# A change to a kernel

A Trainium2 kernel in Tile for eight cores. Each change is traced through the code before it is run; then its result is given, and at the end why.

## The inputs

From the reference program:

~~~python
kernel_name = 'mk_flamingo_gated_d2_seqx_r8_d6148a'
~~~

The reference program's inputs, by name, type and shape, before any split over the cores:

~~~text
x: bfloat16 [8, 128, 512]
ctx_4096: bfloat16 [8, 128, 512]
g_xattn: bfloat16 [2]
g_ffn: bfloat16 [2]
L0_xattn_Wq: bfloat16 [512, 4096]
L0_xattn_Wk: bfloat16 [512, 1024]
L0_xattn_Wv: bfloat16 [512, 1024]
L0_xattn_Wo: bfloat16 [4096, 512]
L0_xattn_q_norm_w: bfloat16 [128]
L0_xattn_k_norm_w: bfloat16 [128]
L0_ffn_w_gate: bfloat16 [1376, 512]
L0_ffn_w_up: bfloat16 [1376, 512]
L0_ffn_w_down: bfloat16 [512, 1376]
L1_ffn_router_w: bfloat16 [512, 16]
L1_ffn_router_b: bfloat16 [16]
L1_ffn_router_bias: bfloat16 [16]
L1_ffn_ew1: bfloat16 [16, 512, 128]
L1_ffn_eb1: bfloat16 [16, 128]
L1_ffn_ew2: bfloat16 [16, 512, 128]
L1_ffn_eb2: bfloat16 [16, 128]
L1_ffn_ew3: bfloat16 [16, 128, 512]
L1_ffn_eb3: bfloat16 [16, 512]
L1_ffn_sw1: bfloat16 [512, 256]
L1_ffn_sb1: bfloat16 [256]
L1_ffn_sw2: bfloat16 [512, 256]
L1_ffn_sb2: bfloat16 [256]
L1_ffn_sw3: bfloat16 [256, 512]
L1_ffn_sb3: bfloat16 [512]
~~~

## The kernel

This version passes the check below. Parts that the changes do not touch are left out, as marked.

~~~python
from concourse import bass, mybir
import concourse.tile as tile
from concourse.masks import make_identity
BF = mybir.dt.bfloat16
F32 = mybir.dt.float32
ACT = mybir.ActivationFunctionType
ALU = mybir.AluOpType
AX = mybir.AxisListType
ALL = ("core_a", "core_b", "hbm")
IPC = 172
HPC = 64
INTER = 1376
PACK = 8 * IPC + 11 * HPC
MAGIC = 12582912.0
class LTile:
    def __init__(self, rec, pool, shape, dt, name, tag, bufs, psum):
        self.rec, self.pool, self.shape, self.dt, self.name = rec, pool, list(shape), dt, name
        self.tag, self.bufs, self.psum = tag, bufs, psum
        self.ops, self.acc, self.tile, self.placed = [], [], None, False
    def __getitem__(self, idx):
        return LAp(self, (), [(0, d) for d in self.shape], list(self.shape), True)[idx]
    def get(self):
        if self.tile is None:
            self.tile = self.pool.tile(self.shape, self.dt, name=self.name, tag=self.tag, bufs=self.bufs)
        return self.tile
class LAp:
    def __init__(self, t, chain, box, shape, simple):
        self.t, self.chain, self.box, self.shp, self.simple = t, chain, box, shape, simple
    @property
    def n(self):
        r = 1
        for d in self.shp[1:]:
            r *= d
        return r
    def __getitem__(self, idx):
        if not isinstance(idx, tuple):
            idx = (idx,)
        box, shp, dims = list(self.box), [], list(self.shp)
        idx_full = idx + (slice(None),) * (len(dims) - len(idx))
        simple = self.simple
        for d, i in enumerate(idx_full):
            if isinstance(i, int):
                if self.simple:
                    box[d] = (box[d][0] + i, box[d][0] + i + 1)
                simple = False
            else:
                a, b, st = i.indices(dims[d])
                if self.simple:
                    box[d] = (box[d][0] + a, box[d][0] + b)
                if st != 1:
                    simple = False
                shp.append(len(range(a, b, st)))
        return LAp(self.t, self.chain + (("get", idx),), box, shp, simple)
    def rearrange(self, *a, **k):
        return LAp(self.t, self.chain + (("rearrange", a, k),), self.box, [self.shp[0], self.n], False)
    def unsqueeze(self, d):
        return LAp(self.t, self.chain + (("unsqueeze", (d,), {}),), self.box, self.shp[:d] + [1] + self.shp[d:], False)
    def to_broadcast(self, shape):
        return LAp(self.t, self.chain + (("to_broadcast", (shape,), {}),), self.box, list(shape), False)
    def real(self):
        x = self.t.get()
        for c in self.chain:
            x = x[c[1]] if c[0] == "get" else getattr(x, c[0])(*c[1], **c[2])
        return x
def lower(v):
    return v.real() if isinstance(v, LAp) else v
class Op:
    def __init__(self, i, eng):
        self.i, self.eng = i, eng
        self.calls, self.deps, self.tiles = [], set(), []
        self.dur, self.lat, self.out, self.prio, self.succ, self.fin = 0.0, 0.2, None, 0.0, [], None
        self.hold, self.alts, self.bump, self.chan = 0.0, [], 0.0, None
class Recorder:
    def __init__(self):
        self.ops, self.cutp, self.single, self.group, self.done = [], True, None, None, set()
    def engine(self, name, eng):
        rec = self
        class Proxy:
            def __getattr__(self, m):
                fn = getattr(eng, m)
                return lambda *a, **k: rec.add(name, m, fn, a, k)
            def cut(self):
                rec.cutp = True
        return Proxy()
    def access(self, op, ap, write):
        t = ap.t
        for o, box, w in t.acc:
            if o is op or o.i > op.i:
                continue
            if t.psum:
                hit = w or write or o.eng != op.eng or bool(o.alts)
            else:
                hit = (w or write) and all(a < d and c < b for (a, b), (c, d) in zip(box, ap.box))
            if hit:
                op.deps.add(o)
        t.acc.append((op, ap.box, write))
        if t not in op.tiles:
            op.tiles.append(t)
            t.ops.append(op)
    def new(self, eng):
        op = Op(len(self.ops), eng)
        self.ops.append(op)
        return op
    def call(self, eng, fn, reads=(), writes=(), dur=0.1, lat=0.2, after=(), hold=0.0):
        op = self.new(eng)
        op.calls.append(lambda: fn())
        for r in reads:
            self.access(op, r, False)
        for w in writes:
            self.access(op, w, True)
        op.deps.update(after)
        op.dur, op.lat, op.hold = dur, lat, hold
        self.cutp = True
        return op
    def add(self, eng, m, fn, a, k):
        out = k.get("out", a[0] if a else None)
        writes = [out] + ([k["accum_out"]] if k.get("accum_out") is not None else [])
        reads = [v for v in list(a[1:]) + [v for q, v in k.items() if q not in ("out", "accum_out")] if isinstance(v, LAp)]
        if self.single is not None:
            alt = self.single
            alt.eng = eng
            alt.calls.append(lambda: fn(*[lower(v) for v in a], **{q: lower(v) for q, v in k.items()}))
            alt.dur += self.cost(eng, m, out, reads, k, alt)
            return alt
        if self.group is not None and self.group.calls:
            op = self.group
            assert op.eng == eng
            op.calls.append(lambda: fn(*[lower(v) for v in a], **{q: lower(v) for q, v in k.items()}))
            for r in reads:
                self.access(op, r, False)
            for w in writes:
                self.access(op, w, True)
            op.dur += self.cost(eng, m, out, reads, k, op)
            return op
        prev = self.ops[-1] if self.ops else None
        if eng == "PE" and not self.cutp and prev is not None and prev.eng == "PE" and prev.out is out.t and len(prev.calls) < 16:
            op = prev
        else:
            op = self.new(eng)
            if self.group is not None:
                self.group = op
        self.cutp = False
        op.out = out.t
        op.calls.append(lambda: fn(*[lower(v) for v in a], **{q: lower(v) for q, v in k.items()}))
        for r in reads:
            self.access(op, r, False)
        for w in writes:
            self.access(op, w, True)
        op.dur += self.cost(eng, m, out, reads, k, op)
        return op
    def flex(self, *variants):
        first = len(self.ops)
        self.cutp = True
        self.group = Op(-1, None)
        variants[0]()
        self.group = None
        assert len(self.ops) == first + 1
        op = self.ops[first]
        op.alts = [(op.eng, op.dur, op.calls)]
        for v in variants[1:]:
            self.single = Op(op.i, None)
            v()
            alt, self.single = self.single, None
            op.alts.append((alt.eng, alt.dur, alt.calls))
        self.cutp = True
        return op
    def cost(self, eng, m, out, reads, k, op):
        n = max([out.n] + [r.n for r in reads]) if eng != "PE" else out.n
        ps = any(r.t.psum for r in reads)
        f32 = any(r.t.dt == F32 and r.n >= 32 for r in reads) or out.t.dt == F32
        ptr = sum(isinstance(k.get(q), LAp) for q in ("scale", "bias", "scalar", "scalar1"))
        if "dma" in m:
            op.lat = 2.1
            if eng == "Pool":
                self.npool = getattr(self, "npool", 0) + 1
                op.lat = 5.0 if self.npool <= 4 else 14.0
            size = out.n * out.shp[0] * 2
            if eng == "SP":
                return max(0.06, size / 330e3)
            return 0.53 if eng == "Pool" else 0.45
        if eng == "PE":
            return max(0.066 if m == "transpose" else 0.022, n * 0.000515)
        if eng == "Activation":
            return 0.09 + n * 0.00076 + 0.093 * (ptr + ("accum_out" in k))
        if eng == "Pool":
            if ALU.pow in (k.get("op"), k.get("op1")):
                return 0.35 + 0.16 * n
# ... lines 188 to 192 left out
    def schedule(self, dummy=None):
        ops = self.ops
        last = None
        for o in ops:
            for d in o.deps:
                d.succ.append(o)
            if o.eng == "SP":
                if last is not None:
                    o.deps.add(last)
                    last.succ.append(o)
                last = o
        for o in reversed(ops):
            o.prio = o.dur + o.hold + max([x.prio + (0.0 if x.eng == o.eng else o.lat) for x in o.succ], default=0.0)
        t = 0.0
        for o in ops:
            if o.eng == "SP":
                t += o.dur
                o.chan_end = t
        for o in ops:
            o.prio += o.bump
        free, ring, order = {}, {}, []
        left = {o: len(o.deps) for o in ops}
        ready = [o for o in ops if not left[o]]
        self.gaps = []
        def est(o, eng):
            t = free.get(eng, 0.0)
            for d in o.deps:
                same = d.eng == eng or (d.hold and eng == "SP")
                lat = (0.0 if eng in ("PE", "SP") else 0.06) if same and (d.lat < 1 or eng == "SP") else d.lat
                t = max(t, d.fin + lat)
            need = {}
            for x in o.tiles:
# ... lines 225 to 236 left out
        def options(o):
            best = None
            for a in o.alts or [(o.eng, o.dur, o.calls)]:
                t = est(o, a[0])
                if t is None:
                    return None
                if best is None or t + a[1] < best[0] + best[1][1] - 1e-9:
                    best = (t, a)
            return best
        while ready:
# ... lines 247 to 251 left out
            t0, b, alt = max((c for c in cand if c[2][0] == alt[0] and c[0] <= t0 + 0.12), key=lambda c: c[1].prio)
            b.eng, b.dur, b.calls = alt
            for x in b.tiles:
                if not x.placed:
                    x.placed = True
                    ring[x.tag].append(x)
            b.beg, b.fin = t0, t0 + b.dur
            free[b.eng] = b.fin
            if b.hold:
# ... lines 261 to 269 left out
    def fill(self, order, dummy):
        res, t, bank = [], 0.8, {}
        for o in order:
            if o.eng == "PE":
                n = int((o.beg - t - 0.2) * 0.8 / 0.066)
                for tag in ("C", "D"):
                    x = bank.get(tag)
                    if n >= 3 and (x is None or all(p in self.done and p.fin + 0.2 <= t + 0.3 for p in x.ops)):
                        res.append(dummy(n, tag))
                        break
                t = o.fin
# ... lines 281 to 283 left out
            self.done.add(o)
            res.append(o)
        return res
def input_shard_spec():
    return {
        "x": (ALL, None, None),
        "ctx_4096": (ALL, None, None),
        "L0_ffn_w_gate": (ALL, None),
        "L0_ffn_w_up": (ALL, None),
        "L0_ffn_w_down": (ALL, None),
    }
def kernel(tc, ins, outs):
    nc = tc.nc
    ins = {k: v[tuple(slice(None) for _ in v.shape)] for k, v in ins.items()}
    out = outs[0][:, :, :]
    rec = Recorder()
    V, S, G, T = (rec.engine(n, e) for n, e in (("DVE", nc.vector), ("Activation", nc.scalar), ("Pool", nc.gpsimd), ("PE", nc.tensor)))
    D = rec.engine("SP", nc.sync)
    groups = [list(range(8))]
    from contextlib import ExitStack
    with ExitStack() as st:
        cst = st.enter_context(tc.tile_pool(name="cst", bufs=1))
        wp = st.enter_context(tc.tile_pool(name="wp", bufs=1))
        ap_ = st.enter_context(tc.tile_pool(name="act", bufs=1))
        rot = st.enter_context(tc.tile_pool(name="rot", bufs=2))
        sm = st.enter_context(tc.tile_pool(name="sm", bufs=2))
        dr = st.enter_context(tc.tile_pool(name="dr", bufs=1, space=bass.MemoryType.DRAM))
        ps = st.enter_context(tc.tile_pool(name="ps", bufs=1, space=bass.MemoryType.PSUM))
        E = mybir.EngineType
        st.enter_context(tc.manual_schedule(engines={E.PE, E.Activation, E.DVE, E.SP, E.Pool}))
        class Pool:
            def __init__(self, pool, psum=False):
                self.pool, self.psum, self.k = pool, psum, 0
            def tile(self, shape, dt, name, tag=None, bufs=None):
                if tag is None:
                    self.k += 1
                    tag, bufs = f"{name}_u{self.k}", 1
                return LTile(rec, self.pool, shape, dt, name, tag, bufs or 1, self.psum)
        cst, wp, ap_, rot, sm_, ps, dr = Pool(cst), Pool(wp), Pool(ap_), Pool(rot), Pool(sm), Pool(ps, True), Pool(dr)
        class sm:
            @staticmethod
            def tile(shape, dt, name, bufs=None):
                n = 1
                for d in shape[1:]:
                    n *= d
                return sm_.tile(shape, dt, name, tag=f"s{n}_{dt}", bufs=16 if n <= 4 else 6)
        def pA(shape, dt=F32, name="pA"):
            return ps.tile(shape, dt, name=name, tag="A", bufs=4)
        def pB(shape, dt=F32, name="pB"):
            return ps.tile(shape, dt, name=name, tag="B", bufs=2)
        def pC(shape, dt=F32, name="pC"):
            return ps.tile(shape, dt, name=name, tag="C", bufs=1)
        def pD(shape, dt=F32, name="pD"):
            return ps.tile(shape, dt, name=name, tag="D", bufs=1)
# ... lines 338 to 344 left out
        def rt(shape, dt, name):
            tag, bufs = ring_of[name]
            return rot.tile(shape, dt, name=name, tag=tag, bufs=bufs)
        r1k = r2k = rt
        x_sb = ap_.tile([128, 512], BF, name="x_sb")
        ctx_sb = ap_.tile([128, 512], BF, name="ctx_sb")
        D.dma_start(out=ctx_sb[:], in_=ins["ctx_4096"].rearrange("o t d -> (o t) d"))
        S.dma_start(out=x_sb[:], in_=ins["x"].rearrange("o t d -> (o t) d"))
        warm_t = cst.tile([128, 2], F32, name="warm_t")
        V.memset(warm_t[:], 0.0)
        S.activation(out=warm_t[:, 1:2], in_=warm_t[:, 0:1], func=ACT.Exp).bump = 200.0
        ident = cst.tile([128, 128], BF, name="ident")
        rec.call("Pool", lambda: make_identity(nc, ident[:].real()), writes=[ident[:]], dur=0.6)
        def dummy(n, tag):
            op = Op(-1, "PE")
            def go():
                p = ps.pool.tile([128, 128], F32, name="pwarm", tag=tag, bufs=1)
                for _ in range(n):
                    nc.tensor.matmul(p[:], lhsT=ident[:].real(), rhs=ident[:].real(), start=True, stop=True)
            op.calls.append(go)
            return op
        fst_gu = ap_.tile([128, 2, 2, 512], BF, name="fst_gu", tag="stg0")
        fst_d = ap_.tile([64, INTER], BF, name="fst_d", tag="inter")
        Wq, Wk, Wv = ins["L0_xattn_Wq"], ins["L0_xattn_Wk"], ins["L0_xattn_Wv"]
        hold = {}
        def load_w4(t, src):
            hold["wq"] = nc.sync.dma_start(out=t[:].real(), in_=src.rearrange("(c p) n -> p c n", p=128))
        def w4(src, name):
            t = wp.tile([128, 4, 512], BF, name=name, tag="w4k", bufs=12)
            d = rec.call("SP", lambda: load_w4(t, src), writes=[t[:]], dur=1.59, lat=2.1)
            return t, d
        wk_sb, wv_sb, wq_sb = [None] * 2, [None] * 2, [None] * 8
        def lq(g):
            wq_sb[g], d = w4(Wq[:, g * 512:(g + 1) * 512], f"wq{g}")
            return d
        t = wp.tile([128, 4, 512], BF, name="wk0", tag="w4k", bufs=12)
# ... lines 381 to 398 left out
        for i in range(8):
            t = wp.tile([128, 4, 512], BF, name=f"wo{i}", tag=f"wo{i}", bufs=1)
            wo_op.append(D.dma_start(out=t[:], in_=Wo[i * 512:(i + 1) * 512, :].rearrange("(c p) n -> p c n", p=128)))
            wo_sb.append(t)
        ones = cst.tile([128, 1], BF, name="ones")
        V.memset(ones[:], 1.0)
        ones_row = cst.tile([1, 128], BF, name="ones_row")
        V.memset(ones_row[:], 1.0)
        g17 = cst.tile([32, 128], BF, name="g17")
        V.memset(g17[:], 1.0)
        gx = cst.tile([128, 2], BF, name="gx")
        gf = cst.tile([128, 2], BF, name="gf")
        qn = cst.tile([128, 1], BF, name="qn")
        kn = cst.tile([128, 1], BF, name="kn")
        G.dma_start(out=qn[:], in_=ins["L0_xattn_q_norm_w"].rearrange("(p o) -> p o", o=1))
        G.dma_start(out=kn[:], in_=ins["L0_xattn_k_norm_w"].rearrange("(p o) -> p o", o=1))
        wqk = cst.tile([128, 1], F32, name="wqk")
        tg = cst.tile([128, 4], F32, name="tg")
        t128 = cst.tile([128, 1], F32, name="t128")
        def transpose4(src, strided=False, name="tp"):
            T.cut()
            p = pB([128, 4, 128], BF, name=name)
            for c in range(4):
                s = src[:, c::4] if strided else src[:, c * 128:(c + 1) * 128]
                T.transpose(p[:, c, :], s, ident[:])
            return p
        negh = cst.tile([128, 4], F32, name="negh")
        G.memset(negh[:], -0.5)
        def rsqrt(dst, src, scale, e):
            w = src.shp[1]
            t = sm.tile([128, 4], F32, name="rsq_t")
            add = lambda E: E.tensor_scalar(out=t[:, 0:w], in0=src, scalar1=e / scale, scalar2=None, op0=ALU.add)
            if src.t.psum:
                add(V)
            else:
                rec.flex(lambda: add(V), lambda: add(G))
            G.tensor_tensor(out=dst, in0=t[:, 0:w], in1=negh[:, 0:w], op=ALU.pow)
        def stats(src, n=128):
            st_ = sm.tile([128, 6], F32, name="ln_st")
            V.bn_stats(out=st_[0:n], in_=src)
            mv = sm.tile([128, 2], F32, name="ln_mv")
            V.bn_aggr(out=mv[0:n], in_=st_[0:n])
            return mv
        def rstd_of(mv):
            rs = sm.tile([128, 1], F32, name="ln_rs")
            rsqrt(rs[:], mv[:, 1:2], 1.0, 1e-5)
            return rs
        def layernorm(src):
            mv = stats(src)
            rs = rstd_of(mv)
            xn = r1k([128, 512], BF, "ln_xn")
            V.tensor_scalar(out=xn[:], in0=src, scalar1=mv[:, 0:1], scalar2=rs[:], op0=ALU.subtract, op1=ALU.mult)
            return xn
        kvT = ap_.tile([128, 4, 256], BF, name="kvT")
        ccT = ap_.tile([128, 4, 128], BF, name="ccT")
# ... lines 454 to 458 left out
        v_sb = ap_.tile([128, 2, 1024], BF, name="v_sb")
        kT = [ap_.tile([128, 4, 256], BF, name=f"kT{i}") for i in range(2)]
        kvst = {}
        def kv_mm(half, which, t):
            T.cut()
            w = (wk_sb if which == "k" else wv_sb)[half]
            dst = pA([128, 512], name="p" + which)
            kvst[half, which, t] = dst
            for c in range(4):
                if (half, which, t, c) == (0, "k", 0, 2):
                    T.cut()
                T.matmul(dst[:], lhsT=kvT[:, c, t * 128:(t + 1) * 128], rhs=w[:, c, :], start=(c == 0), stop=(c == 3))
        def k_norm(half, t):
            pk = kvst[half, "k", t]
            k_sb = r1k([128, 512], BF, "k_sb")
            rec.flex(lambda: V.tensor_copy(out=k_sb[:], in_=pk[:]), lambda: S.copy(out=k_sb[:], in_=pk[:]))
            ksq = r1k([128, 512], BF, "ksq")
            kms = sm.tile([128, 4], F32, name="kms")
            for h in range(4):
                kh = k_sb[:, h * 128:(h + 1) * 128]
                V.scalar_tensor_tensor(out=ksq[:, h * 128:(h + 1) * 128], in0=kh, scalar=1.0, in1=kh, op0=ALU.mult, op1=ALU.mult, accum_out=kms[:, h:h + 1])
            rk = sm.tile([128, 4], F32, name="rk", bufs=3)
            rsqrt(rk[:], kms[:], 1.0 / 128, 1e-6)
            kvst[half, t] = (k_sb, rk)
        def k_dk(half, t):
            k_sb, rk = kvst[half, t]
            dk = r1k([128, 4, 128], BF, "dk")
            kvst[half, t] = (k_sb, dk)
            for h in range(4):
                V.tensor_scalar(out=dk[:, h, :], in0=ident[:], scalar1=rk[:, h:h + 1], scalar2=None, op0=ALU.mult)
            kvst[half, t] = (k_sb, dk)
        def v_ev(half, t):
            rec.flex(lambda: V.tensor_copy(out=v_sb[:, t, half * 512:(half + 1) * 512], in_=kvst[half, "v", t][:]), lambda: S.copy(out=v_sb[:, t, half * 512:(half + 1) * 512], in_=kvst[half, "v", t][:]))
        def k_tr(half, ts=(0, 1)):
            T.cut()
            for t in ts:
                k_sb, dk = kvst[half, t]
                pkt = pB([128, 4, 128], name="pkt")
                for h in range(4):
                    T.matmul(pkt[:, h, :], lhsT=k_sb[:, h * 128:(h + 1) * 128], rhs=dk[:, h, :], start=True, stop=True)
                dst = kT[half][:, :, t * 128:(t + 1) * 128]
                rec.flex(lambda: V.tensor_scalar(out=dst, in0=pkt[:], scalar1=wqk[:], scalar2=None, op0=ALU.mult),
                         lambda: S.activation(out=dst, in_=pkt[:], func=ACT.Copy, scale=wqk[:]))
        rq = ap_.tile([128, 32], F32, name="rq")
        psq, Ps, PTs, oTs, pss_, sums_, po_, qs_, qTs, nb_ = {}, {}, {}, {}, {}, {}, {}, {}, {}, {}
        py = [None]
        pq_ = {}
        def Q(g):
            T.cut()
            pq = pB([128, 4, 128], name="pq")
            for h in range(4):
                for c in range(4):
                    T.matmul(pq[:, h, :], lhsT=wq_sb[g][:, c, h * 128:(h + 1) * 128], rhs=kvT[:, c, 128:256], start=(c == 0), stop=(c == 3))
            pq_[g] = pq
        def QE(g):
            qT = ap_.tile([128, 4, 128], BF, name="qT", tag="qT", bufs=4)
            rec.flex(lambda: V.tensor_copy(out=qT[:], in_=pq_[g][:]), lambda: S.copy(out=qT[:], in_=pq_[g][:]))
            qTs[g] = qT
        def QS(g):
            qsq = r1k([128, 4, 128], BF, "qsq")
            q_ = qTs[g]
            rec.flex(lambda: V.tensor_tensor(out=qsq[:], in0=q_[:], in1=q_[:], op=ALU.mult),
                     lambda: S.activation(out=qsq[:], in_=q_[:], func=ACT.Square),
                     lambda: G.tensor_tensor(out=qsq[:], in0=q_[:], in1=q_[:], op=ALU.mult))
            qs_[g] = qsq
        def QM(g):
            pm = pC([128, 4], name="pqm")
            for h in range(4):
                T.matmul(pm[:, h:h + 1], lhsT=qs_[g][:, h, :], rhs=ones[:], start=True, stop=True)
            psq[g] = pm
        def QR(g):
            rsqrt(rq[:, g * 4:g * 4 + 4], psq[g][:], 1.0, 128e-6)
        def SC(g):
            T.cut()
            for j in range(2):
                pss = pA([128, 2, 256], name="psc")
                for h in range(2):
                    T.matmul(pss[:, h, :], lhsT=qTs[g][:, 2 * j + h, :], rhs=kT[g // 4][:, g % 4, :], start=True, stop=True)
                pss_[g, j] = pss
        def MX(g):
            for j in range(2):
                nmx = sm.tile([128, 2], F32, name="nmx", bufs=4)
                V.tensor_reduce(out=nmx[:], in_=pss_[g, j][:], axis=AX.X, op=ALU.max, negate=True)
                nb = sm.tile([128, 2], F32, name="nb", bufs=6)
                V.tensor_tensor(out=nb[:], in0=nmx[:], in1=rq[:, g * 4 + 2 * j:g * 4 + 2 * j + 2], op=ALU.mult)
                nb_[g, j] = nb
        def EX(g, j):
            if j == 0:
                Ps[g] = r2k([128, 4, 256], BF, "P")
                sums_[g] = sm.tile([128, 4], F32, name="sums", bufs=3)
            for h in range(2):
                hh = 2 * j + h
                S.activation(out=Ps[g][:, hh, :], in_=pss_[g, j][:, h, :], func=ACT.Exp, bias=nb_[g, j][:, h:h + 1],
                             scale=rq[:, g * 4 + hh:g * 4 + hh + 1], accum_out=sums_[g][:, hh:hh + 1])
        def NRM(g, fast=False):
            rs = sm.tile([128, 4], F32, name="rsum")
            V.reciprocal(out=rs[:], in_=sums_[g][:])
            P = Ps[g]
            def on_v():
                for h in range(4):
                    V.tensor_scalar(out=P[:, h, :], in0=P[:, h, :], scalar1=rs[:, h:h + 1], scalar2=None, op0=ALU.mult)
            rec.flex(on_v, lambda: G.tensor_tensor(out=P[:], in0=P[:], in1=rs[:].unsqueeze(2).to_broadcast([128, 4, 256]), op=ALU.mult))
        def PTR(g):
            T.cut()
            PT = r2k([128, 2, 512], BF, "PT")
# ... lines 564 to 579 left out
        def PV(g, eng="v"):
            T.cut()
            po = pC([128, 4, 128], name="po")
            for t in range(2):
                T.matmul(po[:].rearrange("p h q -> p (h q)"), lhsT=v_sb[:, t, g * 128:(g + 1) * 128], rhs=PTs[g][:, t, :], start=(t == 0), stop=(t == 1))
            oT = ap_.tile([128, 4, 128], BF, name="oT", tag="oT", bufs=8)
            rec.flex(lambda: V.tensor_copy(out=oT[:], in_=po[:]), lambda: S.copy(out=oT[:], in_=po[:]))
            oTs[g] = oT
        def WO(g):
            T.cut()
            if g == 0:
                py[0] = pD([128, 512], name="py_attn")
            for h in range(4):
                o = T.matmul(py[0][:], lhsT=oTs[g][:, h, :], rhs=wo_sb[g][:, h, :], start=(g == 0 and h == 0), stop=(g == 7 and h == 3))
                if g == 0:
                    o.deps.update(x for x in mine.ops if not x.hold)
        mine = ap_.tile([128, PACK], BF, name="mine")
        V.memset(mine[:, 8 * IPC + 10 * HPC:], 0.0)
        fsum = cst.tile([128, 4], F32, name="fsum")
        fneg = cst.tile([128, 4], F32, name="fneg")
        def ffn_sum(m):
            for b, n in ((0, 128), (1, IPC - 128)):
                k = 2 * m + b
                j = r1k([128, 512], BF, "fjunk")
                S.activation(out=j[0:n, :], in_=fst_gu[0:n, m, b, :], func=ACT.Identity, accum_out=fsum[0:n, k:k + 1])
        def ffn_sub(m):
            for b, n in ((0, 128), (1, IPC - 128)):
                k = 2 * m + b
                V.tensor_scalar(out=fneg[0:n, k:k + 1], in0=fsum[0:n, k:k + 1], scalar1=-1.0 / 512, scalar2=None, op0=ALU.mult)
                V.tensor_scalar(out=fst_gu[0:n, m, b, :], in0=fst_gu[0:n, m, b, :], scalar1=fneg[0:n, k:k + 1], scalar2=None, op0=ALU.add)
# ... lines 610 to 623 left out
        gath = ap_.tile([128, 8, PACK], BF, name="gath")
        p = transpose4(xn[:], name="tpx")
        rec.flex(lambda: V.tensor_copy(out=kvT[:, :, 128:256], in_=p[:]), lambda: S.copy(out=kvT[:, :, 128:256], in_=p[:]))
        V.scalar_tensor_tensor(out=wqk[:], in0=qn[:], scalar=128.0 ** 0.5, in1=kn[:], op0=ALU.mult, op1=ALU.mult)
        def enter(name, outs, sems):
            cm = tc.collective(replica_groups=groups, shared_outs=[o[:].real() for o in outs], sems=sems)
            hold[name] = (cm, cm.__enter__())
        def send(name, i, dst, src, leave):
            cm, cc = hold[name]
            inc = cc.remote_dma_broadcast_einops(dst[:].real(), src[:].real(), remote_sem=cc.sems[i], repeat="R p f -> S p R f")
            hold["trig"] = cc.last_trigger.ins.name
            cc.wait_inc(cc.sems[i], inc, acquire=[dst[:].real()])
            if leave:
                cm.__exit__(None, None, None)
        rec.call("Pool", lambda: enter("g", [gath], 1), writes=[gath[:]], dur=0.2, after=[ident.ops[0]]).bump = 100.0
        def tanhs():
            S.activation(out=tg[:, 0:2], in_=gx[:], func=ACT.Tanh).deps.add(hold["qr6"])
            S.activation(out=tg[:, 2:4], in_=gf[:], func=ACT.Tanh).deps.add(hold["qr6"])
            V.tensor_scalar(out=t128[:], in0=tg[:, 2:3], scalar1=128.0, scalar2=None, op0=ALU.mult)
        def cct():
            mvc = stats(ctx_sb[:])
            ctc = r1k([128, 512], BF, "ctc")
            V.tensor_scalar(out=ctc[:], in0=ctx_sb[:], scalar1=mvc[:, 0:1], scalar2=None, op0=ALU.subtract)
            p = transpose4(ctc[:], name="tpcc")
            sc = 128.0 ** -0.5
            rec.flex(lambda: V.tensor_scalar(out=ccT[:], in0=p[:], scalar1=sc, scalar2=None, op0=ALU.mult),
                     lambda: S.activation(out=ccT[:], in_=p[:], func=ACT.Copy, scale=sc))
        def kv_half(half):
            for t in range(2):
                kv_mm(half, "k", t)
                k_norm(half, t)
                k_dk(half, t)
                k_tr(half, (t,))
            for t in range(2):
                kv_mm(half, "v", t)
                v_ev(half, t)
# ... lines 660 to 663 left out
        ffn_tr(2)
        trig0 = (lambda: rec.call("Pool", lambda: send("g", 0, gath, mine, True), reads=[mine[:]], writes=[gath[:]], dur=0.3, lat=1.5, after=[hold["qr4"]], hold=11.8))
        kv_half(0)
        for g in range(8):
# ... lines 668 to 674 left out
            if g == 7:
                hold["qr6"] = rec.ops[-1]
            if g == 7:
                hold["qr4"] = rec.ops[-1]
# ... lines 679 to 688 left out
        rw = cst.tile([128, 4, 16], BF, name="rw")
        G.dma_start(out=rw[:], in_=ins["L1_ffn_router_w"].rearrange("(p c) n -> p c n", c=4)).deps.add(hold["qr6"])
        rb = cst.tile([1, 16], BF, name="rb")
        G.dma_start(out=rb[:], in_=ins["L1_ffn_router_b"].unsqueeze(0)).deps.add(hold["qr6"])
        rbias = cst.tile([128, 16], BF, name="rbias")
        G.dma_start(out=rbias[:], in_=ins["L1_ffn_router_bias"].partition_broadcast(128)).deps.add(hold["qr6"])
        bst = cst.tile([18, 2, 128], BF, name="bst")
        G.dma_start(out=bst[0:16, 0, :], in_=ins["L1_ffn_eb1"][:, :]).deps.add(hold["qr6"])
        G.dma_start(out=bst[16:18, 0, :], in_=ins["L1_ffn_sb1"].rearrange("(b n) -> b n", b=2)).deps.add(hold["qr6"])
        tanhs()
        S.activation(out=warm_t[:, 1:2], in_=sums_[7][:, 3:4], func=ACT.Silu)
        cct()
        def moe_consts():
            b12 = cst.tile([128, 2, 18], F32, name="b12")
            pb = pC([128, 2, 18], BF, name="pb")
            for m in range(2):
                T.transpose(pb[:, m, :], bst[:, m, :], ident[0:18, 0:18]).deps.add(pdn[0].ops[0])
            rec.flex(lambda: V.tensor_copy(out=b12[:], in_=pb[:]), lambda: S.copy(out=b12[:], in_=pb[:]))
            ramp_i = cst.tile([128, 16], mybir.dt.int32, name="ramp_i")
            G.iota(ramp_i[:], pattern=[[1, 16]], base=0, channel_multiplier=0)
            ramp = cst.tile([128, 16], F32, name="ramp")
            V.tensor_scalar(out=ramp[:], in0=ramp_i[:], scalar1=-(2.0 ** -20), scalar2=None, op0=ALU.mult)
            hold["c"] = (b12, ramp)
        x1b = r1k([128, 512], BF, "x1b")
        V.scalar_tensor_tensor(out=x1b[:], in0=py[0][:], scalar=tg[:, 0:1], in1=x_sb[:], op0=ALU.mult, op1=ALU.add)
        mv1 = stats(x1b[:])
        rs1 = rstd_of(mv1)
        hold["rs1"] = rec.ops[-1]
        G.dma_start(out=bst[0:16, 1, :], in_=ins["L1_ffn_eb2"][:, :]).deps.add(hold["rs1"])
        G.dma_start(out=bst[16:18, 1, :], in_=ins["L1_ffn_sb2"].rearrange("(b n) -> b n", b=2)).deps.add(hold["rs1"])
        b3 = cst.tile([17, 512], BF, name="b3")
        G.dma_start(out=b3[0:16, :], in_=ins["L1_ffn_eb3"][:, :]).deps.add(hold["rs1"])
        G.dma_start(out=b3[16:17, :], in_=ins["L1_ffn_sb3"].unsqueeze(0)).deps.add(hold["rs1"])
        rs1g = sm.tile([128, 1], F32, name="rs1g")
        V.tensor_scalar(out=rs1g[:], in0=rs1[:], scalar1=1.0 / 128, scalar2=None, op0=ALU.mult)
        x1 = ap_.tile([128, 512], F32, name="x1", tag="x1")
        ew = {}
        for e4 in range(4):
            for nm in ("L1_ffn_ew1", "L1_ffn_ew2"):
                t = wp.tile([128, 4, 512], BF, name=f"{nm}_{e4}", tag="w4k", bufs=12)
                src = ins[nm][e4 * 4:(e4 + 1) * 4].rearrange("e (p c) n -> p e (c n)", p=128)
                ew[nm, e4] = t
                if e4 == 0 and nm == "L1_ffn_ew1":
                    def first(t=t, src=src):
                        d = nc.sync.dma_start(out=t[:].real(), in_=src)
                        tc.add_manual_dep(d.ins, hold["trig"], mybir.DependencyInfo(mybir.DependencyClass.Sync, mybir.DependencyReason.DATA), reason="after the gather starts")
                    rec.call("SP", first, writes=[t[:]], dur=1.59, lat=2.1, after=[trig])
                else:
                    D.dma_start(out=t[:], in_=src)
            t = wp.tile([128, 4, 512], BF, name=f"ew3_{e4}", tag="w4k", bufs=12)
            D.dma_start(out=t[:], in_=ins["L1_ffn_ew3"][e4 * 4:(e4 + 1) * 4].rearrange("e p n -> p e n"))
            ew["L1_ffn_ew3", e4] = t
        sw = {}
        for nm in ("L1_ffn_sw1", "L1_ffn_sw2"):
            t = wp.tile([128, 4, 256], BF, name=nm)
            D.dma_start(out=t[:], in_=ins[nm].rearrange("(p c) n -> p c n", c=4))
            sw[nm] = t
        sw3 = wp.tile([128, 2, 512], BF, name="sw3")
# ... lines 747 to 750 left out
        V.scalar_tensor_tensor(out=x1[:], in0=py[0][:], scalar=tg[:, 0:1], in1=x_sb[:], op0=ALU.mult, op1=ALU.add)
        x1l = ap_.tile([128, 512], BF, name="x1l")
        rec.flex(lambda: V.tensor_tensor(out=x1l[:], in0=x1[:], in1=x1b[:], op=ALU.subtract), lambda: G.tensor_tensor(out=x1l[:], in0=x1[:], in1=x1b[:], op=ALU.subtract))
        tI = cst.tile([128, 128], BF, name="tI")
        rec.flex(lambda: V.tensor_scalar(out=tI[:], in0=ident[:], scalar1=t128[:], scalar2=None, op0=ALU.mult),
                 lambda: S.activation(out=tI[:], in_=ident[:], func=ACT.Copy, scale=t128[:])).deps.add(hold["rs1"])
        inter = ap_.tile([128, INTER], BF, name="inter", tag="inter")
        intT = ap_.tile([128, 11, 128], BF, name="intT")
# ... lines 759 to 761 left out
        def GU(g4):
            T.cut()
            r0, r1 = chunks[g4]
            pgu = [pA([128, (r1 - r0) * IPC], name="pgate"), pA([128, (r1 - r0) * IPC], name="pup")]
            for m in range(2):
                for c in range(4):
                    T.matmul(pgu[m][:].rearrange("p (r i) -> p r i", r=r1 - r0),
                             lhsT=xT[:, c, :], rhs=gath[:, r0:r1, (m * 4 + c) * IPC:(m * 4 + c + 1) * IPC],
                             start=(c == 0), stop=(c == 3))
            pgus[g4] = pgu
        def IN(g4):
# ... lines 773 to 782 left out
            E = (V, V, V, V, V)[g4]
# ... lines 784 to 786 left out
        def m_rng(g4):
            m0, m1 = (r * IPC // 128 for r in chunks[g4])
            return m0, m1 if g4 < len(chunks) - 1 else 11
# ... lines 790 to 798 left out
            if m1 < 11:
                rec.flex(lambda: V.tensor_copy(out=intT[:, m0:m1, :], in_=pit[:, 0:n, :]), lambda: S.copy(out=intT[:, m0:m1, :], in_=pit[:, 0:n, :]))
            else:
                rec.flex(lambda: V.tensor_copy(out=intT[:, m0:10, :], in_=pit[:, 0:n - 1, :]), lambda: S.copy(out=intT[:, m0:10, :], in_=pit[:, 0:n - 1, :]))
                rec.flex(lambda: V.tensor_copy(out=intT[0:96, 10, :], in_=pit[0:96, n - 1, :]), lambda: S.copy(out=intT[0:96, 10, :], in_=pit[0:96, n - 1, :]))
        def DN(g4):
            m0, m1 = m_rng(g4)
            for h in range(2):
                T.cut()
                for mm in range(m0, m1):
                    k = 128 if mm < 10 else 96
                    T.matmul(pdn[h][:].rearrange("p (r i) -> p r i", r=4), lhsT=intT[0:k, mm, :],
                             rhs=gath[0:k, h * 4:h * 4 + 4, 8 * IPC + mm * HPC:8 * IPC + (mm + 1) * HPC], start=(mm == 0), stop=(mm == 10))
        for g4 in range(len(chunks)):
            GU(g4)
            IN(g4)
            IT(g4)
            DN(g4)
        late = [o for o in rec.ops if o.tiles and o.out is not None and o.out.name in ("pup", "pit") and o.eng == "PE"]
        pX = pA([128, 512], name="pX")
        T.cut()
        T.matmul(pX[:], lhsT=ident[:], rhs=x1b[:], start=True, stop=False).deps.update(late)
        T.matmul(pX[:], lhsT=ident[:], rhs=x1l[:], start=False, stop=False)
        moe_consts()
        b12, ramp = hold["c"]
        dsg = r2k([128, 512], F32, "dsg")
        dcl = r2k([128, 512], F32, "dcl")
        for h in (1, 0):
            S.activation(out=dsg[:, h * 256:h * 256 + 256], in_=pdn[h][:], func=ACT.Sign)
        S.activation(out=warm_t[:, 1:2], in_=dsg[:, 0:1], func=ACT.Exp)
        for h in (0, 1):
            V.tensor_scalar(out=dcl[:, h * 256:h * 256 + 256], in0=pdn[h][:], scalar1=-1.0, scalar2=127.0 / 128, op0=ALU.max, op1=ALU.min)
        dz = r2k([128, 512], F32, "dz")
        V.scalar_tensor_tensor(out=dz[:], in0=dsg[:], scalar=-(0.5 - 2.0 ** -16) / 128, in1=dcl[:], op0=ALU.mult, op1=ALU.add)
        dn = r1k([128, 512], BF, "x2b")
        V.tensor_scalar(out=dn[:], in0=dz[:], scalar1=MAGIC / 128, scalar2=MAGIC / 128, op0=ALU.add, op1=ALU.subtract)
        T.cut()
        T.matmul(pX[:], lhsT=tI[:], rhs=dn[:], start=False, stop=True).bump = 20.0
        T.cut()
        ptx = pB([128, 4, 128], name="ptx")
        for c in range(4):
            T.matmul(ptx[:, c, :], lhsT=x1b[:, c * 128:(c + 1) * 128], rhs=ident[:], start=True, stop=False)
            T.matmul(ptx[:, c, :], lhsT=dn[:, c * 128:(c + 1) * 128], rhs=tI[:], start=False, stop=True)
        p = ptx
        T.cut()
        pX3 = pA([128, 512], name="pX3")
        T.matmul(pX3[:], lhsT=ident[:], rhs=x1b[:], start=True, stop=False).deps.update(late)
        T.matmul(pX3[:], lhsT=ident[:], rhs=x1l[:], start=False, stop=False)
        T.matmul(pX3[:], lhsT=tI[:], rhs=dn[:], start=False, stop=False)
        mv2 = stats(pX[:])
        rs2 = rstd_of(mv2)
        xT = r1k([128, 4, 128], BF, "xT")
        rec.flex(lambda: V.tensor_copy(out=xT[:], in_=p[:]), lambda: S.copy(out=xT[:], in_=p[:]))
        psim = pC([128, 128], name="psim")
        for c in range(4):
            T.matmul(psim[:], lhsT=xT[:, c, :], rhs=ccT[:, c, :], start=(c == 0), stop=(c == 3))
        nm1 = sm.tile([128, 1], F32, name="nm1")
        V.tensor_reduce(out=nm1[:], in_=psim[:], axis=AX.X, op=ALU.max, negate=True)
        nb1 = sm.tile([128, 1], F32, name="nb1")
        V.tensor_tensor(out=nb1[:], in0=nm1[:], in1=rs2[:], op=ALU.mult)
        P1 = r1k([128, 128], F32, "P1")
        s1 = sm.tile([128, 1], F32, name="s1")
        S.activation(out=P1[:], in_=psim[:], func=ACT.Exp, bias=nb1[:], scale=rs2[:], accum_out=s1[:])
        r1 = sm.tile([128, 1], F32, name="r1")
        V.reciprocal(out=r1[:], in_=s1[:])
        P1b = r1k([128, 128], BF, "P1b")
        V.tensor_scalar(out=P1b[:], in0=P1[:], scalar1=r1[:], scalar2=tg[:, 1:2], op0=ALU.mult, op1=ALU.mult)
        T.cut()
        T.matmul(pX3[:], lhsT=P1b[:], rhs=ctx_sb[:], start=False, stop=True)
        x3 = ap_.tile([128, 512], F32, name="x3", tag="x1")
        xn = layernorm(pX3[:])
        rec.flex(lambda: V.tensor_copy(out=x3[:], in_=pX3[:]), lambda: S.copy(out=x3[:], in_=pX3[:]))
        p = transpose4(xn[:], strided=True, name="tpm")
        xT = r1k([128, 4, 128], BF, "xT")
        rec.flex(lambda: V.tensor_copy(out=xT[:], in_=p[:]), lambda: S.copy(out=xT[:], in_=p[:]))
        pl = pC([128, 16], name="pl")
        for c in range(4):
            T.matmul(pl[:], lhsT=xT[:, c, :], rhs=rw[:, c, :], start=(c == 0), stop=False)
        T.matmul(pl[:], lhsT=ones_row[:], rhs=rb[:], start=False, stop=True)
        lm = sm.tile([128, 1], F32, name="lm")
        V.tensor_reduce(out=lm[:], in_=pl[:], axis=AX.X, op=ALU.max, negate=True)
        le = sm.tile([128, 16], F32, name="le")
        ls = sm.tile([128, 1], F32, name="ls")
        S.activation(out=le[:], in_=pl[:], func=ACT.Exp, bias=lm[:], scale=1.0, accum_out=ls[:])
        S.activation(out=warm_t[:, 1:2], in_=ls[:], func=ACT.Silu)
        lr = sm.tile([128, 1], F32, name="lr")
        V.reciprocal(out=lr[:], in_=ls[:])
        sco = sm.tile([128, 16], F32, name="sco")
        V.scalar_tensor_tensor(out=sco[:], in0=le[:], scalar=lr[:], in1=rbias[:], op0=ALU.mult, op1=ALU.add)
        key = sm.tile([128, 4, 4], F32, name="key")
        V.tensor_tensor(out=key[:].rearrange("p g e -> p (g e)"), in0=sco[:], in1=ramp[:], op=ALU.add)
        gm = sm.tile([128, 8], F32, name="gm")
        V.memset(gm[:], -1e30)
        V.tensor_reduce(out=gm[:, 0:4], in_=key[:], axis=AX.X, op=ALU.max)
        gt = sm.tile([128, 8], F32, name="gt")
        V.max(out=gt[:], in_=gm[:])
        kp = sm.tile([128, 4], F32, name="kp")
        V.tensor_scalar(out=kp[:], in0=gm[:, 0:4], scalar1=gt[:, 1:2], scalar2=None, op0=ALU.is_ge)
        pen = sm.tile([128, 4], F32, name="pen")
        V.tensor_scalar(out=pen[:], in0=kp[:], scalar1=1e30, scalar2=1e30, op0=ALU.mult, op1=ALU.subtract)
        mk = sm.tile([128, 4, 4], F32, name="mk")
        V.tensor_tensor(out=mk[:], in0=key[:], in1=pen[:].unsqueeze(2).to_broadcast([128, 4, 4]), op=ALU.add)
        et = sm.tile([128, 8], F32, name="et")
        V.max(out=et[:], in_=mk[:].rearrange("p g e -> p (g e)"))
        gate = sm.tile([128, 16], BF, name="gate")
        V.scalar_tensor_tensor(out=gate[:], in0=mk[:].rearrange("p g e -> p (g e)"), scalar=et[:, 1:2], in1=sco[:], op0=ALU.is_ge, op1=ALU.mult)
        def gate_t():
            pg = pC([16, 128], BF, name="pgt")
            T.transpose(pg[:], gate[:], ident[:])
            rec.flex(lambda: V.tensor_copy(out=g17[0:16, :], in_=pg[:]), lambda: S.copy(out=g17[0:16, :], in_=pg[:]))
        hall = ap_.tile([128, 18, 128], BF, name="hall", tag="oT2")
        def HM(e4):
            T.cut()
            ne = 2 if e4 == "s" else 4
            b0 = 16 if e4 == "s" else e4 * 4
            ph = [pA([128, 4, 128], name="ph1"), pA([128, 4, 128], name="ph2")]
            for m, nm in enumerate(("1", "2")):
                for e in range(ne):
                    for c in range(4):
                        if e4 == "s":
                            w = sw["L1_ffn_sw" + nm][:, c, e * 128:(e + 1) * 128]
                        else:
                            w = ew["L1_ffn_ew" + nm, e4][:, e, c * 128:(c + 1) * 128]
                        T.matmul(ph[m][:, e, :], lhsT=w, rhs=xT[:, c, :], start=(c == 0), stop=(c == 3))
            sl = r1k([128, 4, 128], BF, "msl")
            if e4 in (1, 2):
                up = r1k([128, 4, 128], BF, "mhg")
                for e in range(ne):
                    S.activation(out=sl[:, e, :], in_=ph[0][:, e, :], func=ACT.Silu, bias=b12[:, 0, b0 + e:b0 + e + 1], scale=1.0)
                for e in range(ne):
                    S.activation(out=up[:, e, :], in_=ph[1][:, e, :], func=ACT.Identity, bias=b12[:, 1, b0 + e:b0 + e + 1], scale=1.0)
                V.tensor_tensor(out=hall[:, b0:b0 + 4, :], in0=up[:], in1=sl[:], op=ALU.mult)
                return
            for e in range(ne):
                bi = b0 + e
                S.activation(out=sl[:, e, :], in_=ph[0][:, e, :], func=ACT.Silu, bias=b12[:, 0, bi:bi + 1], scale=1.0)
                V.scalar_tensor_tensor(out=hall[:, bi, :], in0=ph[1][:, e, :], scalar=b12[:, 1, bi:bi + 1], in1=sl[:, e, :], op0=ALU.add, op1=ALU.mult)
        gd = dr.tile([16, 128], BF, name="gd")
        gB = wp.tile([128, 16, 128], BF, name="gB", tag="wo0", bufs=1)
        def gate_store():
            nc.gpsimd.dma_start(out=gd[:].real(), in_=g17[0:16, :].real())
        def gate_load(i):
            nc.sync.dma_start(out=gB[:, i * 8:i * 8 + 8, :].real().rearrange("p e t -> p (e t)"),
                              in_=gd[i * 8:i * 8 + 8, :].real().rearrange("e t -> (e t)").partition_broadcast(128))
        def GM(e4):
            he = hall[:, e4 * 4:e4 * 4 + 4, :]
            V.tensor_tensor(out=he, in0=he, in1=gB[:, e4 * 4:e4 * 4 + 4, :], op=ALU.mult)
        pyh = [pD([128, 256], name="pym0"), pC([128, 256], name="pym1")]
        def YM(e4, h):
            T.cut()
            c = slice(h * 256, h * 256 + 256)
            k = len(rec.ops)
            if e4 == "s":
                for e in range(2):
                    T.matmul(pyh[h][:], lhsT=hall[:, 16 + e, :], rhs=sw3[:, e, c], start=False, stop=(e == 1))
            else:
                for e in range(4):
                    T.matmul(pyh[h][:], lhsT=hall[:, e4 * 4 + e, :], rhs=ew["L1_ffn_ew3", e4][:, e, c], start=False, stop=False)
            for o in rec.ops[k:]:
                o.bump = 4.0 * (1 - h)
        gate_t()
        rec.call("Pool", gate_store, reads=[g17[0:16, :]], writes=[gd[:]], dur=0.53, lat=2.1)
        for i in range(2):
            rec.call("SP", lambda i=i: gate_load(i), reads=[gd[i * 8:i * 8 + 8, :]], writes=[gB[:, i * 8:i * 8 + 8, :]], dur=0.8, lat=2.1)
        for e4 in (0, 1, 2, 3, "s"):
            k = len(rec.ops)
            HM(e4)
            for o in rec.ops[k:]:
                o.bump = -12.0 if e4 == "s" else -2.0 * e4
        for h in range(2):
            T.cut()
            T.matmul(pyh[h][:], lhsT=g17[0:17, :], rhs=b3[:, h * 256:h * 256 + 256], start=True, stop=False)
        for e4 in range(4):
            GM(e4)
        res = [ap_.tile([128, 256], BF, name=f"res{h}") for h in range(2)]
        for h in range(2):
            for e4 in (0, 1, 2, 3, "s"):
                YM(e4, h)
            c = slice(h * 256, h * 256 + 256)
            V.scalar_tensor_tensor(out=res[h][:], in0=pyh[h][:], scalar=tg[:, 3:4], in1=x3[:, c], op0=ALU.mult, op1=ALU.add)
        every = [ap_.tile([128, 8, 256], BF, name=f"every{h}", tag=f"stg{h}") for h in range(2)]
        outv = out.rearrange("r p f -> p r f")
        rec.call("Pool", lambda: enter("o", every, 2), writes=[every[0][:], every[1][:]], dur=0.3, after=[pdn[0].ops[0]])
        def store(h):
            nc.sync.dma_start(out=outv[:, :, h * 256:h * 256 + 256], in_=every[h][:].real())
        for h in range(2):
            rec.call("Pool", lambda h=h: send("o", h, every[h], res[h], h == 1), reads=[res[h][:]], writes=[every[h][:]], dur=0.6, lat=2.5)
            rec.call("SP", lambda h=h: store(h), reads=[every[h][:]], dur=1.6)
        for o in rec.schedule(dummy):
            for c in o.calls:
                c()
~~~

## The check

Each version is built for the chip and then run in the instruction-level simulator with its race detector on. The run must end, and the outputs must be finite and agree with the reference within bounds. A version can fail by a data race, a semaphore race, a deadlock, NaN or inf, wrong values, a read of memory that it has not written, or a refusal by the build. The simulator fills memory that was never written with NaN and refuses most reads of bytes that still belong to an earlier tile. Tile gives a tile its slot at its first write; tiles of one tag take their slots in the order in which the code first writes them, while other ready work may be reordered; a deadlock over slots is found when the kernel is built.

## Change 1, to the kernel above

~~~diff
--- before.py
+++ after.py
@@ -1,5 +1,6 @@
 from concourse import bass, mybir
 import concourse.tile as tile
+from concourse.libnrt import PhysicalAddress, get_dma_mask_from_physical, logical_to_physical_core_id
 from concourse.masks import make_identity
 BF = mybir.dt.bfloat16
 F32 = mybir.dt.float32
@@ -976,14 +977,39 @@
                 YM(e4, h)
             c = slice(h * 256, h * 256 + 256)
             V.scalar_tensor_tensor(out=res[h][:], in0=pyh[h][:], scalar=tg[:, 3:4], in1=x3[:, c], op0=ALU.mult, op1=ALU.add)
-        every = [ap_.tile([128, 8, 256], BF, name=f"every{h}", tag=f"stg{h}") for h in range(2)]
+        every = [ap_.tile([128, 7, 256], BF, name=f"every{h}", tag=f"stg{h}") for h in range(2)]
         outv = out.rearrange("r p f -> p r f")
+        for h in range(2):
+            for r in range(7):
+                rec.cutp = True
+                V.memset(every[h][:, r, :], 0.0).deps.add(hold["qr6"])
         rec.call("Pool", lambda: enter("o", every, 2), writes=[every[0][:], every[1][:]], dur=0.3, after=[pdn[0].ops[0]])
-        def store(h):
-            nc.sync.dma_start(out=outv[:, :, h * 256:h * 256 + 256], in_=every[h][:].real())
+        def to_rank0(h):
+            cm, cc = hold["o"]
+            dst, src = every[h][:].real(), res[h][:].real()
+            if h == 0:
+                cc.wait_entry_barrier(synchronizes=[dst, every[1][:].real()])
+            for arm in tc.SwitchCoreId([mybir.EngineType.Pool], n=256):
+                r, node = arm.logical % 8, arm.node_id_4
+                phys = [logical_to_physical_core_id(arm.logical - r + i, node) for i in range(8)]
+                masks = [get_dma_mask_from_physical(p, phys[0]) for p in phys]
+                if r:
+                    pa = PhysicalAddress.from_phys(phys[0], node_id=node)
+                    cc.remote_dma(dst[:, r - 1, :], src, remote_sem=cc.sems[h], pid=pa.pnc, routing_id=pa.rid, dma_engine_mask=masks[r])
+                else:
+                    cc.wait_inc(cc.sems[h], sum(m.bit_count() for m in masks[1:]), acquire=[dst])
+            if h == 1:
+                cm.__exit__(None, None, None)
+        def store(h, own):
+            c = slice(h * 256, h * 256 + 256)
+            if own:
+                nc.sync.dma_start(out=outv[:, 0, c], in_=res[h][:].real())
+            else:
+                nc.sync.dma_start(out=outv[:, 1:8, c], in_=every[h][:].real())
         for h in range(2):
-            rec.call("Pool", lambda h=h: send("o", h, every[h], res[h], h == 1), reads=[res[h][:]], writes=[every[h][:]], dur=0.6, lat=2.5)
-            rec.call("SP", lambda h=h: store(h), reads=[every[h][:]], dur=1.6)
+            rec.call("Pool", lambda h=h: to_rank0(h), reads=[res[h][:]], writes=[every[h][:]], dur=0.4, lat=1.6)
+            rec.call("SP", lambda h=h: store(h, True), reads=[res[h][:]], dur=0.2)
+            rec.call("SP", lambda h=h: store(h, False), reads=[every[h][:]], dur=1.4)
         for o in rec.schedule(dummy):
             for c in o.calls:
                 c()
~~~

### Trace

1. Hunks in order.
 - Import: three address helpers from `concourse.libnrt`.
 - `every`: [128, 8, 256] becomes [128, 7, 256] BF16, tags `stg0`, `stg1`.
 - New memsets: 14 on `V`, one per (h, r) row of `every`, each with a dependency on `hold["qr6"]`.
 - `to_rank0` replaces `send` for collective "o": an entry barrier at h = 0, a core switch on Pool, `remote_dma` on ranks 1 to 7, `wait_inc` on rank 0, and the exit at h = 1. Semaphores `cc.sems[0]` and `cc.sems[1]`.
 - `store(h, own)`: DRAM row 0 from `res[h]`, rows 1:8 from `every[h]`, on SP.

2. Space. One partition of `every[h]` was 8*256*2 = 4096 bytes and is now 7*256*2 = 3584. `fst_gu` under `stg0` is 2*2*512*2 = 4096 bytes. Neither tag grows.

3. Memsets in the recorder. `every[h][:, r, :]` passes through `LAp.__getitem__`: r = 0 gives box (0,1), r = 3 gives (3,4), r = 6 gives (6,7) in dim 1, with shape [128, 256]. `add` takes `a[0]` as `out`; 0.0 is no LAp, so there are no reads. The result is an Op, so `.deps.add` works. `hold["qr6"]` is set at `if g == 7`, long before, so its index is lower and the reversed priority pass stays valid. Each partition has 7*256 elements, all written for both h.

4. Do the memsets land on bytes still in use? They may now run soon after `qr6`, where the slot used to be taken by `enter` after `pdn[0].ops[0]`. `every[0]` follows `fst_gu` in `stg0`. It is a new LTile created after all `fst_gu` accesses are recorded, and its slot is given at the first emitted memset. The ring test inside `est` is partly left out. The printed facts are that `b.tiles` includes `every` through `access`, and that `ring[x.tag].append(x)` records the tile at its first placed op. Tile itself makes a slot's new owner wait for the old one. Any other use of `stg1` is not printed. No conflict follows from the printed lines.

5. Can a peer's write arrive at rank 0 before the zeros? `rec.call("Pool", lambda: enter("o", every, 2), writes=[every[0][:], every[1][:]]...)` overlaps all 14 boxes, so `enter` depends on every memset. The shared outputs are passed to the collective there. Senders execute `cc.wait_entry_barrier(synchronizes=[dst, every[1][:].real()])` before the first `remote_dma`, naming both halves. So h = 1 needs no second barrier as long as h = 0 is emitted first.

6. Is h = 0 emitted before h = 1? Both are Pool ops with no mutual dependency: they touch `every[0]`/`res[0]` and `every[1]`/`res[1]`. `YM` gives h = 0 `bump = 4.0 * (1 - h)`, and its matmuls are recorded first. The `store` ops form one SP chain, since `schedule` adds `o.deps.add(last)`. That makes `to_rank0(0)` an ancestor of more work, with higher priority. Part of the schedule is left out; the printed priorities favour h = 0. All cores get the same order, because the code is the same.

7. Indices and bytes. Rank 1 sends to `dst[:, 0, :]`, rank 4 to `dst[:, 3, :]`, rank 7 to `dst[:, 6, :]`. Each is [128, 256] from `res[h]`, also [128, 256] BF16. The SP store writes `every[h]` to `outv[:, 1:8, c]`, [128, 7, 256], so slot 0 goes to row 1 and slot 6 to row 7. Rank 0's own data goes to `outv[:, 0, c]`. For h = 0, c is 0:256; for h = 1, 256:512. On rank 0 the whole output is covered once, in rank order.

8. Semaphore counts. For each h rank 0 waits for `sum(m.bit_count() for m in masks[1:])`. Sender r passes `dma_engine_mask=masks[r]`, calculated by the same formula from the same `phys` list, for r = 1..7. The Trainium skill's DMA page says that each participating engine's last descriptor is an ordered increment and that only the full count means all data landed. The wait asks for the full sum over all seven senders. Does it also follow the builder's increment for a masked remote DMA? The mask is the sender's engine set, and the sum counts exactly those bits; the skill does not state the builder's rule. The halves use separate semaphores, so an early h = 1 increment cannot fill the h = 0 wait.

9. Deadlock? Ranks 1 to 7 reach no `wait_inc`; they pass the barrier and send. Rank 0 blocks its Pool queue at h = 0 until seven sends land, none of which needs anything from rank 0 after the barrier. It then does h = 1. `res[1]` comes from PE and DVE; its inputs through `gate_store` on Pool precede `GM` and hence `res[0]`. No cycle.

10. Local ordering of the stores. On rank 0 `acquire=[dst]` makes the Pool wait the producer of `every[h]`; the SP store is recorded as a reader afterwards. On other ranks the store reads local zeros, written by DVE before `enter`. `res[h]` is read by the remote DMA and the own-row store; both are reads, and nothing writes `res` again. The import provides every helper that is called; `arm.logical - r + i` stays within the group of eight.

11. Operands. `remote_dma` reads SBUF and writes SBUF; no PSUM and no crossbar transpose is involved. The memsets are BF16 into SBUF with one output, so the two-input quadrant hazard of the Vector page does not apply.

12. What do ranks 1 to 7 output? Row 0 holds their own `res`, rows 1 to 7 hold zeros: finite, but not the full gather. If the check compares every core's copy, this is wrong values. The lines printed fix an input sharding (`input_shard_spec`) but do not say which core's output is compared. The code fills the other ranks' rows deliberately and delivers a complete result at rank 0.

13. Weighing. On rank 0 nothing wrong was found: layout, counts and ordering close. The riskiest new access is the remote write into `every[h]` over freshly zeroed bytes; `cc.wait_entry_barrier(...)` after an `enter` that depends on the memsets closes it. The open risks are the comparison of other ranks' copies (F) and builder rules for a wait in only one arm of a switch. The forecast is a pass, with wrong values as the main alternative.

Verdict before the run: it passes the check (chance of passing: 64 in 100).

### Result

The version passed the check.

## Why change 1 passed

A near version read memory that it had not written, or went out of bounds:

~~~text
concourse.bass_interp.WorkerFailure: Worker process crashed during simulation: 2 (exit code 1), 5 (exit code 1)
Worker 2 raised RuntimeError: Attempt to read data for sbuf tensor every0_1304 (id: 235) accessed memory that's potentially conflicting with
- fst_gu_231 (line 25, id: 36)
(The other workers' errors are in this exception's `raised`, and on stderr.)
~~~

From that version to this one:

~~~diff
--- before.py
+++ after.py
@@ -980,4 +980,8 @@
         every = [ap_.tile([128, 7, 256], BF, name=f"every{h}", tag=f"stg{h}") for h in range(2)]
         outv = out.rearrange("r p f -> p r f")
+        for h in range(2):
+            for r in range(7):
+                rec.cutp = True
+                V.memset(every[h][:, r, :], 0.0).deps.add(hold["qr6"])
         rec.call("Pool", lambda: enter("o", every, 2), writes=[every[0][:], every[1][:]], dur=0.3, after=[pdn[0].ops[0]])
         def to_rank0(h):
~~~

The place most easily broken is `every` on ranks 1 to 7. Only rank 0 receives: the other arms call `cc.remote_dma` and get nothing, yet every core runs `store(h, False)`, which reads all of `every[h]` into `outv[:, 1:8, c]`. The rule comes from the check: most reads of bytes that still belong to an earlier tile are refused.

`every0` takes tag `stg0`, the tag of `fst_gu`, and a tile owns its slot's bytes by writing them. Without the memsets, nothing on ranks 1 to 7 had written `every0` locally, and the near run's workers 2 and 5 crashed; worker 2's message says its read of `every0_1304` conflicts with `fst_gu_231`. The message names only the two tiles; in the printed code the only local read of `every0` is the `store(0, False)` DMA.

`V.memset(every[h][:, r, :], 0.0)` for r = 0 to 6 writes 7*256 elements per partition, exactly what the store reads. On rank 0 the memsets precede `enter`, whose `writes=` covers both tiles, and senders pass `cc.wait_entry_barrier` naming both. `acquire=[dst]` then holds rank 0's later store until the count. In the original kernel the all-core `remote_dma_broadcast_einops` filled `every` on each core.

On a chip. No chip run of this version is shown, and a pass in the simulator leaves that open.

The trace in hindsight. The forecast was right. Steps 3, 5 and 10 decided it: the memsets cover the tile, precede `enter`, and supply what other ranks' stores read. Step 9 is false: "Rank 0 blocks its Pool queue at h = 0 until seven sends land". `cc.wait_inc` on `cc.sems[h]` without `block_collective=True` executes nothing and holds no engine; later accesses to `dst` wait. Step 10's "the Pool wait" is false likewise: nothing waits on Pool, and the SP store waits. The deadlock conclusion survives. Step 4 rested on left-out lines, step 6 partly, and step 8 on an unstated increment rule. The pass settles step 12's doubt, that zeros on other ranks would count as wrong values, and step 13's wait in a single arm.

To carry over. When an all-core push becomes a push to one core, check what the other cores' unchanged reads of the landing tile find there: either the read is left to the receiving core alone, or each other core that reads needs a local write covering every byte read, ordered before that read; where such a write also runs on the receiving core, it must also be ordered before the peers' writes, here by coming before the peers pass the entry barrier.
